# A change to a kernel

A Trainium2 kernel in raw Bass. Each change is traced through the code before it is run; then its result is given, and at the end why.

## The inputs

From the reference program:

~~~python
kernel_name = 'mk_seq_preln_d1_jaxref_r8_b95a69'
~~~

The reference program's inputs, by name, type and shape:

~~~text
L0_attn_x: float32 [4, 512, 128]
L0_attn_ln_g: float32 [128]
L0_attn_ln_b: float32 [128]
L0_attn_W_in: float32 [128, 512]
L0_attn_conv_w: float32 [256, 4]
L0_attn_conv_b: float32 [256]
L0_attn_W_xp: float32 [256, 40]
L0_attn_W_dt: float32 [8, 256]
L0_attn_b_dt: float32 [256]
L0_attn_A_log: float32 [256, 16]
L0_attn_D_param: float32 [256]
L0_attn_W_out: float32 [256, 128]
L0_attn_res_scale: float32 [1]
L0_ffn_t_emb: float32 [4, 128]
L0_ffn_sw1: float32 [128, 256]
L0_ffn_sb1: float32 [256]
L0_ffn_sw3: float32 [128, 256]
L0_ffn_sb3: float32 [256]
L0_ffn_sw2: float32 [256, 128]
L0_ffn_sb2: float32 [128]
L0_ffn_w1: float32 [8, 128, 128]
L0_ffn_b1: float32 [8, 128]
L0_ffn_w2: float32 [8, 128, 128]
L0_ffn_b2: float32 [8, 128]
~~~

## The kernel

This version passes the check below. Parts that the changes do not touch are left out, as marked.

~~~python
import concourse.bass as bass
from concourse import mybir
from contextlib import ExitStack
SEQS, T, D = 4, 512, 128
E, N, R, TAPS = 256, 16, 8, 4
HALF = 2
CH = T // 128
EXPERTS, CLASS = 8, T // 8
HID = 256
VECS = 2 + 5 * HALF + EXPERTS
VECS1 = 2 + 2 * HALF
EPS = 1e-5
KEEP = T + TAPS - 1
PAIRS = N // 2
WARM = 10
UNITS = SEQS * N
DECAYS, DRIVES, HCS, BANKS = 3, 3, 3, 2
LEAD = 2
ON_POOL = ()
VIA_RING = (0, 2, 3)
ROW_DT, ROWS = 2 * N, 2 * N + R
FIRST = {
    "PE": [("warm", 0), ("cols", 0), ("tr1", 0), ("u0a", 0), ("u0b", 0), ("u1a", 0), ("u1b", 0), ("xd", 0),
           ("tr1", 1), ("dt0", 0)],
    "ACT": [("cols", 0), ("tr1", 0), ("a_exp", 0), ("u0", 0), ("u1", 0), ("soft", 0), ("xd", 0), ("sp0", 0), ("exp", 0)],
    "DVE": [("ln1", 0), ("xn", 0), ("w_conv", 0), ("w_xp", 0), ("ln1", 1), ("ln1", 2), ("ln1", 3), ("a_neg", 0),
            ("xn", 1), ("xn", 2), ("xn", 3), ("tr1", 1), ("wdt0", 0)],
    "POOL": [("fac1", 0), ("fac1", 1), ("facr", 0)],
    "SP": [("bc_out", 0)],
}
EARLY = {
    "PE": {0: [("dt1", 0)], 5: [("cols2", 0)], 6: [("tr1", 2)], 8: [("tr1", 3)], 10: [("bias", 0)],
           11: [("z0", 0), ("z1", 0)]},
    "DVE": {5: [("cols2", 0)], 11: [("bias", 0)]},
    "ACT": {1: [("sp1", 0)], 6: [("tr1", 2)], 8: [("tr1", 3), ("xres", 0)], 10: [("xres", 1)], 11: [("z", 0)],
            13: [("xres", 2)], 14: [("xres", 3)]},
    "POOL": {2: [("wdt1", 0)], 13: [("gate0", 0)]}, "SP": {},
}
PROJ = {
    "PE": {0: ["u0a"], 1: ["u0b"], 2: ["u1a"], 3: ["u1b"], 4: ["xd"], 7: ["z0", "z1"], 9: ["dt0", "dt1"]},
# ... lines 41 to 45 left out
FFN = {
# ... lines 47 to 53 left out
LAST = {
# ... lines 55 to 57 left out
    "DVE": [("y1", 3), ("gate1", 3), ("wo", 3), ("ln2", 3), ("bt", 2), ("xn2", 3), ("g0", 3), ("g1", 3), ("bt", 3)],
    "POOL": [("fac2", 3), ("x1b", 3)],
    "SP": [("store", 2), ("store", 3)],
}
SPARE = ("g0", "g1", "eu0", "eu1", "fo")
TAKES = {"u0a": ["u0"], "u1a": ["u1"], "fo0": ["fo"],
         **{s: [s] for s in ("cols", "cols2", "bias", "tr1", "z0", "z1", "xd", "dt0", "dt1", "wo", "tr2", "s0", "s1", "g0",
                             "g1", "eu0", "eu1", "bt")}}
FILLS = {"u0b": ["u0"], "u1b": ["u1"], "fo2": ["fo"], **{s: v for s, v in TAKES.items() if s not in ("u0a", "u1a", "fo0")}}
def on_pool(g):
    return g % PAIRS in ON_POOL
def multiplied(g):
    return sum(on_pool(i) == on_pool(g) for i in range(g + 1))
def added_after(g):
    if on_pool(g):
        return []
    return [g, g - 1] if g % PAIRS and on_pool(g - 1) else [g]
TURN = {g: i for i, g in enumerate(a for g in range(UNITS) for a in added_after(g))}
def order(engine):
    yield from FIRST[engine]
    for u in range(UNITS):
        yield ("unit", u)
        yield from EARLY[engine].get(u, [])
        for c in range(SEQS):
            at = u - N * (c - 1)
            yield from ((s, c) for s in PROJ[engine].get(at, []) if c >= 1)
        for c in range(SEQS):
            yield from ((s, c) for s in FFN[engine].get(u - N * (c + 1), []) if (s, c) != ("gate0", 0))
    yield from LAST[engine]
def numbers(steps, spare=()):
    names = [(name, item[1]) for item in order("PE")
             if item[0] in steps and (item[0] != "tr1" or item[1] in VIA_RING) for name in steps[item[0]]]
    names = [(name, b) for name, b in names if b < SEQS - 1 or name not in spare]
    return {name: u for u, name in enumerate(names)}
def experts_of(j):
    return [(11 * j + 7919 * k) % EXPERTS for k in range(2)]
def classes_of(e):
    first, second = [j for j in range(8) if e in experts_of(j)]
    return slice(first, second + 1, second - first)
def build(nc, x, ln_g, ln_b, W_in, conv_w, conv_b, W_xp, W_dt, b_dt, A_log, D_param, W_out, res_scale,
          sw1, sb1, sw3, sb3, sw2, sb2, w1, b1, w2, b2, route, out):
    f32 = mybir.dt.float32
    ALU, ACT = mybir.AluOpType, mybir.ActivationFunctionType
    USES, FILLED = numbers(TAKES, SPARE), numbers(FILLS)
    bc_scratch = nc.dram_tensor("bc_scratch", (SEQS, N, 2, T), f32, kind="Internal").ap()
    with ExitStack() as ctx:
        def sb(name, shape, dt=f32):
            return ctx.enter_context(nc.sbuf_tensor(name, shape, dt))
        def ps(name, shape):
            return ctx.enter_context(nc.psum_tensor(name, shape, f32))
        def sem(name):
            return ctx.enter_context(nc.semaphore(name))
        ident = sb("ident", [128, 128])
        vec_rows, vec_rows2 = sb("vec_rows", [VECS1, 128]), sb("vec_rows2", [VECS - VECS1, 128])
        cols = sb("cols", [128, VECS])
# ... lines 113 to 117 left out
        xp_in = sb("xp_in", [128, HALF, R + 2 * N])
        w_xp = sb("w_xp", [128, HALF, ROWS])
# ... lines 120 to 128 left out
        k_mhalf, k_one, k_mone = (sb(n, [128, SEQS, CH]) for n in ("k_mhalf", "k_one", "k_mone"))
# ... lines 130 to 132 left out
        both, inv1, scale_r, shift_r, inv2 = (
            sb(n, [128, SEQS, CH]) for n in ("both", "inv1", "scale_r", "shift_r", "inv2"))
# ... lines 135 to 137 left out
        small = sb("small", [ROWS, 2, T])
        dt, wdt = sb("dt", [128, 2, HALF, T]), sb("wdt", [128, 2, HALF, T])
        bcbc = sb("bcbc", [128, N, 2, T])
        drive = sb("drive", [128, DRIVES, 2, T])
        hc = sb("hc", [128, HCS, 2, T])
        h_sb, hcp = (sb(n, [128, 2, T]) for n in ("h_sb", "hcp")) if ON_POOL else (None, None)
# ... lines 144 to 150 left out
        xn = [hs1[:, b].rearrange("p (c d) -> p c d", c=CH) for b in range(2)]
# ... lines 152 to 156 left out
        decay = [ps(f"decay{i}", [128, T]) for i in range(DECAYS)]
# ... lines 158 to 162 left out
        const_ok, pad_ok, conv_ok, xpw_ok = (sem(n) for n in ("const_ok", "pad_ok", "conv_ok", "xpw_ok"))
        a_ok, aneg_ok, e2h_ok, bias_ok, cols_ok = (sem(n) for n in ("a_ok", "aneg_ok", "e2h_ok", "bias_ok", "cols_ok"))
        cols2_ok, early_ok, route_ok = sem("cols2_ok"), sem("early_ok"), sem("route_ok")
        stat1_ok, mv1_ok, fac1_ok, facr_ok, stat2_ok, mv2_ok, fac2_ok, var1_ok = (
            sem(n) for n in ("stat1_ok", "mv1_ok", "fac1_ok", "facr_ok", "stat2_ok", "mv2_ok", "fac2_ok", "var1_ok"))
        pool_chain = sem("pool_chain")
        xn_ok, xres_ok, xnT_ok, u2_ok = (sem(n) for n in ("xn_ok", "xres_ok", "xnT_ok", "u2_ok"))
        small_ok, bc_out = sem("small_ok"), sem("bc_out")
        bcbc_in = [sem(f"bcbc_in{i}") for i in range(PAIRS)]
        dt_ok, wdt_ok = sem("dt_ok"), sem("wdt_ok")
        gz_ok = [sem(f"gz_ok{i}") for i in range(2)]
        filled = sem("filled")
        freed = [sem(f"freed{i}") for i in range(BANKS)]
        decay_ok, drive_ok, scan_ok, hc_ok, hcp_ok, yacc_ok = (
            sem(n) for n in ("decay_ok", "drive_ok", "scan_ok", "hc_ok", "hcp_ok", "yacc_ok"))
        yd_ok, yg_ok, x1_ok, x1b_ok, xn2_ok, xT_ok = (sem(n) for n in ("yd_ok", "yg_ok", "x1_ok", "x1b_ok", "xn2_ok", "xT_ok"))
        hs1_ok, hs_ok, he_ok, fo_ok, res_ok = (sem(n) for n in ("hs1_ok", "hs_ok", "he_ok", "fo_ok", "res_ok"))
        stored = [sem(f"stored{i}") for i in range(2)]
        def tokens(v):
            return v.rearrange("(c p) d -> p c d", c=CH)
        def weigh(eng, on, b, hf):
            eng.wait_ge(dt_ok, 2 * b + hf + 1)
            eng.wait_ge(u2_ok, 2 * (b + 1))
            if b >= 2:
                eng.wait_ge(scan_ok, 2 * (N * (b - 2) + PAIRS * (hf + 1)))
            on.tensor_tensor(out=wdt[:, b % 2, hf], in0=dt[:, b % 2, hf], in1=u2[:, b % 2, hf], op=ALU.mult).then_inc(wdt_ok, 1)
        def gate(eng, on, b, hf):
            eng.wait_ge(yd_ok, 2 * b + hf + 1)
            eng.wait_ge(gz_ok[b % 2], 2 * (b // 2) + hf + 1)
            if b == 0:
                eng.wait_ge(e2h_ok, 1)
            if b >= 1:
                eng.wait_ge(x1_ok, b)
            on.tensor_tensor(out=yg[:, hf, :], in0=yd[:, hf, :], in1=gz[:, b % 2, hf], op=ALU.mult).then_inc(yg_ok, 1)
        def store(eng, b, jj):
            at = slice(64 * jj, 64 * jj + 64)
            eng.dma_start(tokens(out[b])[at], res[at, b % 2]).then_inc(stored[b % 2], 16)
        def drives(g):
            return g + 2
        def product(g):
            return hcp if on_pool(g) else hc[:, (multiplied(g) - 1) % HCS]
        def parts(g):
            b, n = divmod(g, N)
            hf, p = divmod(n, PAIRS)
            return b, hf, p
        block = ctx.enter_context(nc.Block())
        @block.sync
        def _(sp):
            for b in range(SEQS):
                for jj in range(2):
                    sp.dma_start(xin[64 * jj:64 * jj + 64, b], tokens(x[b])[64 * jj:64 * jj + 64]).then_inc(x_in[b], 16)
                if b == 0:
                    sp.dma_start(w_in[:, :], W_in).then_inc(in_w_in, 16)
                    sp.dma_start(taps.rearrange("p e k -> p (e k)"),
                                 conv_w.rearrange("e k -> (e k)").partition_broadcast(128)).then_inc(in_w_in, 16)
            for i, vec in enumerate((D_param, sb1, sb3, b1)):
                src = vec if len(vec.shape) == 2 else vec.rearrange("(h p) -> h p", p=128)
                sp.dma_start(vec_rows2[2 * i:2 * i + src.shape[0], :], src).then_inc(in_vecs2, 16)
            sp.dma_start(bias_rows[0:EXPERTS, :], b2).then_inc(in_w_ffn, 16)
            sp.dma_start(bias_rows[EXPERTS:EXPERTS + 1, :], sb2.rearrange("(o d) -> o d", o=1)).then_inc(in_w_ffn, 16)
            sp.dma_start(route_sb[:, :, :], route).then_inc(in_w_ffn, 16)
            sp.dma_start(w_out[:, :, :], W_out.rearrange("(h p) d -> p h d", p=128)).then_inc(in_w_ffn, 16)
            sp.dma_start(w_s1[:, :], sw1).then_inc(in_w_ffn, 16)
            sp.dma_start(w_s3[:, :], sw3).then_inc(in_w_ffn, 16)
            sp.dma_start(w_s2[:, :, :], sw2.rearrange("(h p) d -> p h d", p=128)).then_inc(in_w_ffn, 16)
            sp.dma_start(w_e1[:, :, :], w1.rearrange("e c h -> c e h")).then_inc(in_w_ffn, 16)
            sp.dma_start(w_e2, w2.rearrange("e h c -> h e c")).then_inc(in_w_ffn, 16)
            sp.dma_start(rs_col[:, :], res_scale.partition_broadcast(128)).then_inc(in_w_ffn, 16)
            def load_bc(b, p):
                if b >= 1:
                    g = N * (b - 1) + PAIRS + p
                    sp.wait_ge(drive_ok, drives(g))
                    sp.wait_ge(hcp_ok if on_pool(g) else hc_ok, multiplied(g))
                sp.dma_start(bcbc[:, 2 * p:2 * p + 2].rearrange("p n k t -> p (n k t)"),
                             bc_scratch[b, 2 * p:2 * p + 2].rearrange("n k t -> (n k t)").partition_broadcast(128))\
                  .then_inc(bcbc_in[p], 16)
            for item in order("SP"):
                if item[0] == "unit":
                    b, hf, p = parts(item[1])
                    if hf == 1 and b < SEQS - 1:
                        load_bc(b + 1, p)
                if item[0] == "bc_out":
                    b = item[1]
                    sp.wait_ge(small_ok, b + 1)
                    sp.dma_start(bc_scratch[b].rearrange("n k t -> (n k) t"), small[0:ROW_DT, b % 2, :]).then_inc(bc_out, 16)
                    sp.wait_ge(bc_out, 16 * (b + 1))
                    if b == 0:
                        for p in range(PAIRS):
                            load_bc(b, p)
                if item[0] == "store":
                    b = item[1]
                    sp.wait_ge(res_ok, b + 1)
                    store(sp, b, 0)
                    if b < SEQS - 1:
                        store(sp, b, 1)
            for i in range(2):
                sp.wait_ge(stored[i], 32 * (SEQS // 2))
        @block.gpsimd
        def _(pool):
            chain, tt = [0], nc.gpsimd.tensor_tensor
            def link(ins):
                chain[0] += 1
                ins.then_inc(pool_chain, 1)
                pool.wait_ge(pool_chain, chain[0])
            pool.dma_start(xp_in[:, :, :], W_xp.rearrange("(h p) r -> p h r", p=128)).then_inc(in_w_mid, 16)
            pool.dma_start(w_dt[ROW_DT:ROWS, :], W_dt).then_inc(in_w_mid, 16)
            pool.dma_start(a_log[:, :, :], A_log.rearrange("(h p) n -> p h n", p=128)).then_inc(in_w_scan, 16)
            nc.gpsimd.memset(k_mhalf[:, :, :], -0.5)
            nc.gpsimd.memset(k_one[:, :, :], 1.0)
            nc.gpsimd.memset(k_mone[:, :, :], -1.0)
            nc.gpsimd.memset(k_eps[:, :, :], EPS)
            link(nc.gpsimd.memset(ident[:, :], 0.0))
            nc.gpsimd.affine_select(out=ident[:, :], in_=ident[:, :], compare_op=ALU.not_equal, fill=1.0, base=0,
                                    pattern=[[-1, 128]], channel_multiplier=1).then_inc(const_ok, 1)
            nc.gpsimd.memset(xnT[:, :, 0:TAPS - 1], 0.0).then_inc(pad_ok, 1)
            def unit(g):
                b, hf, p = parts(g)
                if p == 0:
                    pool.wait_ge(wdt_ok, 2 * b + hf + 1)
                if hf == 0:
                    pool.wait_ge(bcbc_in[p], 16 * (b + 1))
                if g >= DRIVES:
                    pool.wait_ge(scan_ok, 2 * (g - DRIVES + 1))
                nc.gpsimd.tensor_tensor(out=drive[:, g % DRIVES],
                                        in0=wdt[:, b % 2, hf].unsqueeze(1).broadcast_to([128, 2, T]),
                                        in1=bcbc[:, 2 * p:2 * p + 2, 0, :], op=ALU.mult).then_inc(drive_ok, 1)
            def c_multiply(g):
                p = parts(g)[2]
                pool.wait_ge(scan_ok, 2 * (g + 1))
                if multiplied(g) > 1:
                    before = max(i for i in range(g) if on_pool(i))
                    pool.wait_ge(yacc_ok, TURN[before] + 1)
                nc.gpsimd.tensor_tensor(out=hcp[:, :, :], in0=h_sb[:, :, :], in1=bcbc[:, 2 * p:2 * p + 2, 1, :],
                                        op=ALU.mult).then_inc(hcp_ok, 1)
            for item in order("POOL"):
                s, b = item[0], item[1]
                if s == "unit":
                    g = item[1]
                    if g == 0:
                        pool.wait_ge(bcbc_in[0], 16)
                        pool.wait_ge(wdt_ok, 1)
                        for k in range(2):
                            nc.gpsimd.tensor_tensor(out=drive[:, 0, k], in0=wdt[:, 0, 0], in1=bcbc[:, k, 0, :],
                                                    op=ALU.mult).then_inc(drive_ok, 1)
                        for ahead in range(1, LEAD):
                            unit(ahead)
                    if g >= 1 and on_pool(g - 1):
                        c_multiply(g - 1)
                    if g + LEAD < UNITS:
                        unit(g + LEAD)
                elif s == "fac1":
                    seqs = slice(0, 1) if b == 0 else slice(1, SEQS)
                    pool.wait_ge(var1_ok, 2 * seqs.stop)
                    tt(out=both[:, seqs, :], in0=both[:, seqs, :], in1=k_mhalf[:, seqs, :], op=ALU.pow).then_inc(fac1_ok, 1)
                elif s == "facr":
                    link(tt(out=inv1[:, :, :], in0=inv1[:, :, :], in1=k_mhalf[:, :, :], op=ALU.pow))
                    tt(out=scale_r[:, :, :], in0=inv1[:, :, :], in1=k_one[:, :, :], op=ALU.add)
                    link(tt(out=shift_r[:, :, :], in0=inv1[:, :, :], in1=mv1[:, :, :, 0], op=ALU.mult))
                    tt(out=shift_r[:, :, :], in0=shift_r[:, :, :], in1=k_mone[:, :, :], op=ALU.mult).then_inc(facr_ok, 1)
                elif s in ("wdt0", "wdt1"):
                    weigh(pool, nc.gpsimd, b, int(s[-1]))
                elif s in ("gate0", "gate1"):
                    gate(pool, nc.gpsimd, b, int(s[-1]))
                elif s == "fac2":
                    pool.wait_ge(mv2_ok, CH * (b + 1))
                    link(tt(out=inv2[:, b, :], in0=mv2[:, b, :, 1], in1=k_eps[:, b, :], op=ALU.add))
                    link(tt(out=inv2[:, b, :], in0=inv2[:, b, :], in1=k_mhalf[:, b, :], op=ALU.pow))
                    link(tt(out=shift2[:, b, :], in0=inv2[:, b, :], in1=mv2[:, b, :, 0], op=ALU.mult))
                    tt(out=shift2[:, b, :], in0=shift2[:, b, :], in1=k_mone[:, b, :], op=ALU.mult).then_inc(fac2_ok, 1)
                elif s == "x1b":
                    if b == 0:
                        pool.wait_ge(bias_ok, 1)
                    if b >= 1:
                        pool.wait_ge(res_ok, b)
                    tt(out=x1b[:, :, :], in0=x1[:, :, :], in1=bias_tok[:, :].unsqueeze(1).broadcast_to([128, CH, D]), op=ALU.add).then_inc(x1b_ok, 1)
        @block.scalar
        def _(act):
            fn = nc.scalar.activation
            for i, vec in enumerate((ln_g, ln_b, conv_b, b_dt)):
                row = i if i < 2 else 2 * i - 2
                src = vec.rearrange("(h p) -> h p", p=128)
                act.dma_start(vec_rows[row:row + src.shape[0], :], src).then_inc(in_vecs, 16)
            def full(step, b):
                act.wait_ge(filled, FILLED[step, b] + 1)
                if (step, b) not in USES:
                    return spare[step], None
                u = USES[step, b]
                return bank[u % BANKS], u % BANKS
            def free(k):
                if k is not None:
                    act.sem_inc(freed[k], 1)
            def exp_set():
                nc.scalar.preload_act_table_set("exp_and_others")
            def decay_row(r):
                g, k = divmod(r, 2)
                b, hf, p = parts(g)
                n = 2 * p + k
                if p == 0:
                    act.wait_ge(dt_ok, 2 * b + hf + 1)
                if r >= DECAYS:
                    act.wait_ge(scan_ok, r - DECAYS + 1)
                fn(decay[r % DECAYS][:, :], dt[:, b % 2, hf, :], ACT.Exp, scale=a_neg[:, hf, n:n + 1]).then_inc(decay_ok, 1)
            def silu_u(hf, b):
                m, k = full(f"u{hf}", b)
                if b >= 2:
                    act.wait_ge(yd_ok, 2 * (b - 1))
                fn(u2[:, b % 2, hf], m[:, :], ACT.Silu, bias=cb_col[:, hf:hf + 1]).then_inc(u2_ok, 1)
                act.wait_ge(u2_ok, 2 * b + hf + 1)
                act.sem_inc(freed[k], 1)
            def silu_z(hf, b):
                m, k = full(f"z{hf}", b)
                if b >= 2:
                    act.wait_ge(yg_ok, 2 * (b - 1))
                fn(gz[:, b % 2, hf], m[:, :], ACT.Silu).then_inc(gz_ok[b % 2], 1)
                act.wait_ge(gz_ok[b % 2], 2 * (b // 2) + hf + 1)
                act.sem_inc(freed[k], 1)
            def softplus(hf, b):
                m, k = full(f"dt{hf}", b)
                fn(dt[:, b % 2, hf], m[:, :], ACT.Softplus, bias=dtb_col[:, hf:hf + 1]).then_inc(dt_ok, 1)
                act.wait_ge(dt_ok, 2 * b + hf + 1)
                act.sem_inc(freed[k], 1)
            def silu_set():
                nc.scalar.preload_act_table_set("silu_and_others")
            def softplus_set():
                nc.scalar.preload_act_table_set("softplus")
# ... lines 388 to 496 left out
        def _(pe):
            mm = nc.tensor.matmul
            def by_class(v):
                return v.rearrange("p (i j) -> p j i", j=8)
            def take(step, b):
                if (step, b) not in USES:
                    return spare[step]
                u = USES[step, b]
                if u >= BANKS:
                    pe.wait_ge(freed[u % BANKS], u // BANKS)
                return bank[u % BANKS]
            def taken(step, b):
                return bank[USES[step, b] % BANKS] if (step, b) in USES else spare[step]
# ... lines 510 to 523 left out
            for item in order("PE"):
# ... lines 525 to 535 left out
                elif s == "warm":
                    pe.wait_ge(const_ok, 1)
                    for i in range(WARM):
                        mm(yacc[:, 0:128], ident[:, :], ident[:, :], start=True, stop=True)
                elif s == "cols":
                    pe.wait_ge(in_vecs, 16 * 4)
                    nc.tensor.transpose(take(s, b)[:, 0:VECS1], vec_rows[:, :], ident[0:VECS1, 0:VECS1]).then_inc(filled, 1)
                elif s == "cols2":
                    pe.wait_ge(in_vecs2, 16 * 4)
                    rows = VECS - VECS1
                    nc.tensor.transpose(take(s, b)[:, 0:rows], vec_rows2[:, :], ident[0:rows, 0:rows]).then_inc(filled, 1)
                elif s == "bias":
                    pe.wait_ge(in_w_ffn, 16 * 10)
                    m = take(s, b)
                    pe.wait_ge(route_ok, 1)
                    mm(m[:, 0:D], route_i[:, :, :].rearrange("e i j -> e (i j)"), bias_rows[:, :],
                       start=True, stop=True).then_inc(filled, 1)
                elif s == "tr1":
                    m = take(s, b) if b in VIA_RING else yacc
                    pe.wait_ge(xn_ok, b + 1)
                    for c in range(CH):
                        ins = nc.tensor.transpose(m[:, c * 128:(c + 1) * 128], xn[b][:, c, :], ident[:, :])
                    ins.then_inc(filled if b in VIA_RING else early_ok, 1)
                elif s in ("u0a", "u0b", "u1a", "u1b"):
                    hf = int(s[1])
                    m = take(s[:2], b) if s[2] == "a" else taken(s[:2], b)
                    if s == "u0a":
                        if b == 0:
                            pe.wait_ge(pad_ok, 1)
                        pe.wait_ge(xnT_ok, b + 1)
                    for k in ((0, 1) if s[2] == "a" else (2, 3)):
                        if b == 0 and hf == 0:
                            pe.wait_ge(conv_ok, k + 1)
                        ins = mm(m[:, :], w_conv[:, k, hf * 128:(hf + 1) * 128], xnT[:, b, k:k + T],
                                 start=(k == 0), stop=(k == TAPS - 1))
                    if s[2] == "b":
                        ins.then_inc(filled, 1)
                elif s in ("z0", "z1"):
                    m = take(s, b)
                    hf = int(s[1])
                    mm(m[:, :], w_in[:, E + hf * 128:E + (hf + 1) * 128], xnT[:, b, TAPS - 1:],
                       start=True, stop=True).then_inc(filled, 1)
                elif s == "xd":
                    m = take(s, b)
                    if b == 0:
                        pe.wait_ge(xpw_ok, 3 * HALF)
                    pe.wait_ge(u2_ok, 2 * (b + 1))
                    for hf in range(HALF):
                        ins = mm(m[0:ROWS, :], w_xp[:, hf, :], u2[:, b % 2, hf], start=(hf == 0), stop=(hf == 1))
                    ins.then_inc(filled, 1)
                elif s in ("dt0", "dt1"):
                    m = take(s, b)
                    hf = int(s[-1])
                    pe.wait_ge(small_ok, b + 1)
                    mm(m[:, :], w_dt[ROW_DT:ROWS, hf * 128:(hf + 1) * 128], small[ROW_DT:ROWS, b % 2],
                       start=True, stop=True).then_inc(filled, 1)
                elif s == "wo":
                    m = take(s, b)
                    pe.wait_ge(yg_ok, 2 * (b + 1))
                    for c in range(CH):
                        for hf in range(HALF):
                            ins = mm(m[:, c * D:(c + 1) * D], yg[:, hf, c * 128:(c + 1) * 128], w_out[:, hf, :],
                                     start=(hf == 0), stop=(hf == 1))
                    ins.then_inc(filled, 1)
                elif s == "tr2":
                    m = take(s, b)
                    pe.wait_ge(xn2_ok, CH * (b + 1))
                    for c in range(CH):
                        ins = nc.tensor.transpose(m[:, c * 128:(c + 1) * 128], xn2[:, c, :], ident[:, :])
                    ins.then_inc(filled, 1)
                elif s in ("s0", "s1", "g0", "g1"):
                    m = take(s, b)
                    hf = int(s[1])
                    pe.wait_ge(xT_ok, b + 1)
                    w = w_s1 if s[0] == "s" else w_s3
                    mm(m[:, :], w[:, hf * 128:(hf + 1) * 128], xT[:, :], start=True, stop=True).then_inc(filled, 1)
                elif s in ("eu0", "eu1"):
                    m = take(s, b)
                    for i in range(4):
                        e = 4 * int(s[2]) + i
                        ins = mm(m[:, i * 128:(i + 1) * 128].rearrange("p (k i) -> p k i", k=2), w_e1[:, e, :],
                                 by_class(xT[:, :])[:, classes_of(e), :], start=True, stop=True)
                    ins.then_inc(filled, 1)
                elif s == "fo0":
                    m = take("fo", b)
                    for hf in range(HALF):
                        pe.wait_ge(hs_ok, 2 * b + hf + 1)
                        mm(m[:, :], w_s2[:, hf, :], hs1[:, hf], start=(hf == 0), stop=False)
                elif s in ("fo1", "fo2"):
                    m = taken("fo", b)
                    part = int(s[2])
                    pe.wait_ge(he_ok, 2 * b + part)
                    if b == 0:
                        pe.wait_ge(e2h_ok, 1)
                    for e in range(4 * part - 4, 4 * part):
                        ins = mm(by_class(m[:, :])[:, classes_of(e), :], w_e2h[:, e, :],
                                 he[:, e, :].rearrange("p (k i) -> p k i", k=2), start=False, stop=(e == EXPERTS - 1))
                    if s == "fo2":
                        ins.then_inc(filled, 1)
                elif s == "bt":
                    m = take(s, b)
                    pe.wait_ge(fo_ok, b + 1)
                    for c in range(CH):
                        ins = nc.tensor.transpose(m[:, c * 128:(c + 1) * 128], fo[:, c * 128:(c + 1) * 128], ident[:, :])
                    ins.then_inc(filled, 1)
        @block.vector
        def _(dve):
            v = nc.vector
            def full(step, b):
                dve.wait_ge(filled, FILLED[step, b] + 1)
                if (step, b) not in USES:
                    return spare[step], None
                u = USES[step, b]
                return bank[u % BANKS], u % BANKS
            def free(k):
                if k is not None:
                    dve.sem_inc(freed[k], 1)
            def stats(src, stat, mv, stat_ok, mv_ok, b):
                for c in range(CH):
                    v.bn_stats(out=stat[:, b, c, :], in_=src[:, c, :]).then_inc(stat_ok, 1)
                for c in range(CH):
                    dve.wait_ge(stat_ok, CH * b + c + 1)
                    v.bn_aggr(out=mv[:, b, c, :], in_=stat[:, b, c, :]).then_inc(mv_ok, 1)
                dve.wait_ge(mv_ok, CH * (b + 1))
            for item in order("DVE"):
                s, b = item[0], item[1]
                if s == "unit":
                    g = item[1]
                    b, hf, p = parts(g)
                    if multiplied(g) > 1:
                        dve.wait_ge(hcp_ok if on_pool(g) else hc_ok, multiplied(g) - 1)
                    if g > 0:
                        dve.wait_ge(drive_ok, drives(g))
                    for k in range(2):
                        r = 2 * g + k
                        dve.wait_ge(decay_ok, r + 1)
                        if g == 0:
                            dve.wait_ge(drive_ok, k + 1)
                        v.tensor_tensor_scan((h_sb if on_pool(g) else h)[:, k], decay[r % DECAYS][:, :], drive[:, g % DRIVES, k], 0.0,
                                             ALU.mult, ALU.add).then_inc(scan_ok, 1)
                    if on_pool(g):
                        continue
                    dve.wait_ge(scan_ok, 2 * g + 2)
                    if hf == 0:
                        dve.wait_ge(bcbc_in[p], 16 * (b + 1))
                    if multiplied(g) > HCS:
                        before = max(i for i in range(g) if not on_pool(i) and multiplied(i) == multiplied(g) - HCS)
                        dve.wait_ge(yacc_ok, TURN[before] + 1)
                    if g == UNITS - 1:
                        for k in range(2):
                            v.tensor_tensor(out=product(g)[:, k], in0=h[:, k], in1=bcbc[:, 2 * p + k, 1, :],
                                            op=ALU.mult).then_inc(hc_ok, 1)
                    else:
                        v.tensor_tensor(out=product(g), in0=h[:, :, :], in1=bcbc[:, 2 * p:2 * p + 2, 1, :],
                                        op=ALU.mult).then_inc(hc_ok, 1)
                elif s == "ln1":
                    dve.wait_ge(x_in[b], 32)
                    stats(xin[:, b], stat1, mv1, stat1_ok, mv1_ok, b)
                    v.tensor_scalar(both[:, b, :], mv1[:, b, :, 1], 1.0 + EPS, EPS * EPS, ALU.mult, ALU.add).then_inc(var1_ok, 1)
                    v.tensor_scalar(inv1[:, b, :], mv1[:, b, :, 1], EPS, None, ALU.add).then_inc(var1_ok, 1)
                elif s == "w_conv":
                    dve.wait_ge(in_w_in, 32)
                    for k in range(TAPS):
                        v.tensor_tensor(out=w_conv[:, k, :], in0=w_in[:, 0:E], in1=taps[:, :, k],
                                        op=ALU.mult).then_inc(conv_ok, 1)
                elif s == "w_xp":
                    dve.wait_ge(in_w_mid, 32)
                    for hf in range(HALF):
                        rows = w_xp[:, hf, 0:ROW_DT].rearrange("p (n k) -> p n k", k=2)
                        v.tensor_copy(rows[:, :, 0], xp_in[:, hf, R:R + N]).then_inc(xpw_ok, 1)
                        v.tensor_copy(rows[:, :, 1], xp_in[:, hf, R + N:R + 2 * N]).then_inc(xpw_ok, 1)
                        v.tensor_copy(w_xp[:, hf, ROW_DT:ROWS], xp_in[:, hf, 0:R]).then_inc(xpw_ok, 1)
                elif s == "a_neg":
                    dve.wait_ge(a_ok, 1)
                    v.tensor_scalar(a_neg[:, :, :], a_exp[:, :, :], -1.0, None, ALU.mult).then_inc(aneg_ok, 1)
                elif s == "cols2":
                    dve.wait_ge(in_w_ffn, 16 * 10)
# ... lines 713 to 715 left out
                    m, k = full(s, b)
                    v.tensor_copy(cols[:, VECS1:VECS], m[:, 0:VECS - VECS1]).then_inc(cols2_ok, 1)
                    dve.wait_ge(cols2_ok, 1)
                    dve.sem_inc(freed[k], 1)
# ... lines 720 to 725 left out
                elif s == "tr1":
                    dve.wait_ge(cols_ok, 1)
                    dve.wait_ge(early_ok, b)
                    v.tensor_scalar(xnT[:, b, TAPS - 1:], yacc[:, :], g_col, b_col, ALU.mult, ALU.add).then_inc(xnT_ok, 1)
                elif s == "xn2":
                    dve.wait_ge(fac2_ok, b + 1)
                    if b >= 1:
                        dve.wait_ge(xT_ok, b)
                    for c in range(CH):
                        v.tensor_scalar(xn2[:, c, :], x1[:, c, :], mv2[:, b, c, 0:1], inv2[:, b, c:c + 1],
                                        ALU.subtract, ALU.mult).then_inc(xn2_ok, 1)
                elif s == "bias":
                    m, k = full(s, b)
                    v.tensor_copy(bias_tok[:, :], m[:, 0:D]).then_inc(bias_ok, 1)
                    dve.wait_ge(bias_ok, 1)
                    dve.sem_inc(freed[k], 1)
                    v.tensor_scalar(w_e2h[:, :, :], w_e2, 0.5, None, ALU.mult).then_inc(e2h_ok, 1)
                elif s == "wdt0":
                    weigh(dve, v, b, 0)
                elif s in ("y0", "y1"):
                    hf = int(s[-1])
                    q = 2 * b + hf
                    dve.wait_ge(yacc_ok, PAIRS * (q + 1))
                    if b == 0:
                        dve.wait_ge(cols2_ok, 1)
                    if q >= 2:
                        dve.wait_ge(yg_ok, q - 1)
                    v.scalar_tensor_tensor(out=yd[:, hf], in0=u2[:, b % 2, hf], scalar=d_col[:, hf:hf + 1], in1=yacc[:, :],
                                           op0=ALU.mult, op1=ALU.add).then_inc(yd_ok, 1)
                elif s == "gate1":
                    gate(dve, v, b, 1)
                elif s == "wo":
                    m, k = full(s, b)
                    dve.wait_ge(xres_ok, CH * (b + 1))
                    if b >= 1:
                        dve.wait_ge(xn2_ok, CH * b)
                        dve.wait_ge(x1b_ok, b)
                    v.scalar_tensor_tensor(out=x1[:, :, :].rearrange("p c d -> p (c d)"), in0=m[:, :], scalar=rs_col[:, :],
                                           in1=xin[:, b].rearrange("p c d -> p (c d)"),
                                           op0=ALU.mult, op1=ALU.add).then_inc(x1_ok, 1)
                    dve.wait_ge(x1_ok, b + 1)
                    dve.sem_inc(freed[k], 1)
                elif s == "ln2":
                    stats(x1, stat2, mv2, stat2_ok, mv2_ok, b)
                elif s in ("g0", "g1"):
                    m, k = full(s, b)
                    hf = int(s[1])
                    dve.wait_ge(hs1_ok, 2 * b + hf + 1)
                    v.scalar_tensor_tensor(out=hs1[:, hf], in0=m[:, :], scalar=sb3_col[:, hf:hf + 1], in1=hs1[:, hf],
                                           op0=ALU.add, op1=ALU.mult).then_inc(hs_ok, 1)
                    dve.wait_ge(hs_ok, 2 * b + hf + 1)
                    free(k)
                elif s == "bt":
                    m, k = full(s, b)
                    dve.wait_ge(x1b_ok, b + 1)
                    if b >= 2:
                        dve.wait_ge(stored[b % 2], 32 * (b // 2))
                    v.scalar_tensor_tensor(out=res[:, b % 2].rearrange("p c d -> p (c d)"), in0=m[:, :], scalar=0.5,
                                           in1=x1b[:, :, :].rearrange("p c d -> p (c d)"),
                                           op0=ALU.mult, op1=ALU.add).then_inc(res_ok, 1)
                    dve.wait_ge(res_ok, b + 1)
                    dve.sem_inc(freed[k], 1)
_INS = ['L0_attn_x', 'L0_attn_ln_g', 'L0_attn_ln_b', 'L0_attn_W_in', 'L0_attn_conv_w', 'L0_attn_conv_b',
# ... lines 789 to 791 left out
def kernel(**inputs):
# ... lines 793 to 798 left out
    for name in _INS:
        a = _np.ascontiguousarray(inputs[name])
        arrays[f"in_{name}_dram"] = a
        args.append(nc.dram_tensor(f"in_{name}_dram", a.shape, _mybir.dt.from_np(a.dtype), kind="ExternalInput").ap())
# ... lines 803 to 809 left out
    args.append(nc.dram_tensor("route_dram", route.shape, _mybir.dt.float32, kind="ExternalInput").ap())
    args.append(nc.dram_tensor("out_0_dram", (SEQS, T, D), _mybir.dt.float32, kind="ExternalOutput").ap())
# ... lines 812 to 815 left out
~~~

## The check

Each version is built for the chip and then run in the instruction-level simulator with its race detector on. The run must end, and the outputs must be finite and agree with the reference within bounds. A version can fail by a data race, a semaphore race, a deadlock, NaN or inf, wrong values, a read of memory that it has not written, or a refusal by the build. The simulator fills memory that was never written with NaN and refuses most reads of bytes that still belong to an earlier tile.

## Change 1, to the kernel above

~~~diff
--- before.py
+++ after.py
@@ -21,17 +21,17 @@
 ROW_DT, ROWS = 2 * N, 2 * N + R
 FIRST = {
     "PE": [("warm", 0), ("cols", 0), ("tr1", 0), ("u0a", 0), ("u0b", 0), ("u1a", 0), ("u1b", 0), ("xd", 0),
-           ("tr1", 1), ("dt0", 0)],
+           ("dt0", 0), ("row0", 0), ("row1", 0), ("row2", 0), ("row3", 0), ("tr1", 1)],
     "ACT": [("cols", 0), ("tr1", 0), ("a_exp", 0), ("u0", 0), ("u1", 0), ("soft", 0), ("xd", 0), ("sp0", 0), ("exp", 0)],
     "DVE": [("ln1", 0), ("xn", 0), ("w_conv", 0), ("w_xp", 0), ("ln1", 1), ("ln1", 2), ("ln1", 3), ("a_neg", 0),
-            ("xn", 1), ("xn", 2), ("xn", 3), ("tr1", 1), ("wdt0", 0)],
+            ("xn", 1), ("xn", 2), ("xn", 3), ("wdt0", 0), ("drive", 0)],
     "POOL": [("fac1", 0), ("fac1", 1), ("facr", 0)],
     "SP": [("bc_out", 0)],
 }
 EARLY = {
     "PE": {0: [("dt1", 0)], 5: [("cols2", 0)], 6: [("tr1", 2)], 8: [("tr1", 3)], 10: [("bias", 0)],
            11: [("z0", 0), ("z1", 0)]},
-    "DVE": {5: [("cols2", 0)], 11: [("bias", 0)]},
+    "DVE": {0: [("tr1", 1)], 5: [("cols2", 0)], 11: [("bias", 0)]},
     "ACT": {1: [("sp1", 0)], 6: [("tr1", 2)], 8: [("tr1", 3), ("xres", 0)], 10: [("xres", 1)], 11: [("z", 0)],
             13: [("xres", 2)], 14: [("xres", 3)]},
     "POOL": {2: [("wdt1", 0)], 13: [("gate0", 0)]}, "SP": {},
@@ -61,7 +61,7 @@
 }
 SPARE = ("g0", "g1", "eu0", "eu1", "fo")
 TAKES = {"u0a": ["u0"], "u1a": ["u1"], "fo0": ["fo"],
-         **{s: [s] for s in ("cols", "cols2", "bias", "tr1", "z0", "z1", "xd", "dt0", "dt1", "wo", "tr2", "s0", "s1", "g0",
+         **{s: [s] for s in ("cols", "cols2", "bias", "tr1", "z0", "z1", "xd", "dt0", "dt1", "row0", "row1", "row2", "row3", "wo", "tr2", "s0", "s1", "g0",
                              "g1", "eu0", "eu1", "bt")}}
 FILLS = {"u0b": ["u0"], "u1b": ["u1"], "fo2": ["fo"], **{s: v for s, v in TAKES.items() if s not in ("u0a", "u1a", "fo0")}}
 def on_pool(g):
@@ -99,7 +99,7 @@
     f32 = mybir.dt.float32
     ALU, ACT = mybir.AluOpType, mybir.ActivationFunctionType
     USES, FILLED = numbers(TAKES, SPARE), numbers(FILLS)
-    bc_scratch = nc.dram_tensor("bc_scratch", (SEQS, N, 2, T), f32, kind="Internal").ap()
+    bc_scratch = nc.dram_tensor("bc_scratch", (SEQS, 2, N, T), f32, kind="Internal").ap()
     with ExitStack() as ctx:
         def sb(name, shape, dt=f32):
             return ctx.enter_context(nc.sbuf_tensor(name, shape, dt))
@@ -168,7 +168,7 @@
         pool_chain = sem("pool_chain")
         xn_ok, xres_ok, xnT_ok, u2_ok = (sem(n) for n in ("xn_ok", "xres_ok", "xnT_ok", "u2_ok"))
         small_ok, bc_out = sem("small_ok"), sem("bc_out")
-        bcbc_in = [sem(f"bcbc_in{i}") for i in range(PAIRS)]
+        b_in, c_in = ([sem(f"{n}_in{i}") for i in range(PAIRS)] for n in ("b", "c"))
         dt_ok, wdt_ok = sem("dt_ok"), sem("wdt_ok")
         gz_ok = [sem(f"gz_ok{i}") for i in range(2)]
         filled = sem("filled")
@@ -233,9 +233,9 @@
                     g = N * (b - 1) + PAIRS + p
                     sp.wait_ge(drive_ok, drives(g))
                     sp.wait_ge(hcp_ok if on_pool(g) else hc_ok, multiplied(g))
-                sp.dma_start(bcbc[:, 2 * p:2 * p + 2].rearrange("p n k t -> p (n k t)"),
-                             bc_scratch[b, 2 * p:2 * p + 2].rearrange("n k t -> (n k t)").partition_broadcast(128))\
-                  .then_inc(bcbc_in[p], 16)
+                for k, loaded in enumerate((b_in[p], c_in[p])):
+                    sp.dma_start(bcbc[:, 2 * p:2 * p + 2, k, :],
+                                 bc_scratch[b, k, 2 * p:2 * p + 2].partition_broadcast(128)).then_inc(loaded, 16)
             for item in order("SP"):
                 if item[0] == "unit":
                     b, hf, p = parts(item[1])
@@ -244,10 +244,10 @@
                 if item[0] == "bc_out":
                     b = item[1]
                     sp.wait_ge(small_ok, b + 1)
-                    sp.dma_start(bc_scratch[b].rearrange("n k t -> (n k) t"), small[0:ROW_DT, b % 2, :]).then_inc(bc_out, 16)
+                    sp.dma_start(bc_scratch[b].rearrange("k n t -> (k n) t"), small[0:ROW_DT, b % 2, :]).then_inc(bc_out, 16)
                     sp.wait_ge(bc_out, 16 * (b + 1))
                     if b == 0:
-                        for p in range(PAIRS):
+                        for p in (*range(1, PAIRS), 0):
                             load_bc(b, p)
                 if item[0] == "store":
                     b = item[1]
@@ -277,10 +277,10 @@
             nc.gpsimd.memset(xnT[:, :, 0:TAPS - 1], 0.0).then_inc(pad_ok, 1)
             def unit(g):
                 b, hf, p = parts(g)
-                if p == 0:
+                if p == 0 or g == 1:
                     pool.wait_ge(wdt_ok, 2 * b + hf + 1)
                 if hf == 0:
-                    pool.wait_ge(bcbc_in[p], 16 * (b + 1))
+                    pool.wait_ge(b_in[p], 16 * (b + 1))
                 if g >= DRIVES:
                     pool.wait_ge(scan_ok, 2 * (g - DRIVES + 1))
                 nc.gpsimd.tensor_tensor(out=drive[:, g % DRIVES],
@@ -299,11 +299,6 @@
                 if s == "unit":
                     g = item[1]
                     if g == 0:
-                        pool.wait_ge(bcbc_in[0], 16)
-                        pool.wait_ge(wdt_ok, 1)
-                        for k in range(2):
-                            nc.gpsimd.tensor_tensor(out=drive[:, 0, k], in0=wdt[:, 0, 0], in1=bcbc[:, k, 0, :],
-                                                    op=ALU.mult).then_inc(drive_ok, 1)
                         for ahead in range(1, LEAD):
                             unit(ahead)
                     if g >= 1 and on_pool(g - 1):
@@ -326,6 +321,9 @@
                 elif s == "fac2":
                     pool.wait_ge(mv2_ok, CH * (b + 1))
                     link(tt(out=inv2[:, b, :], in0=mv2[:, b, :, 1], in1=k_eps[:, b, :], op=ALU.add))
+                    if b == SEQS - 1:
+                        tt(out=inv2[:, b, :], in0=inv2[:, b, :], in1=k_mhalf[:, b, :], op=ALU.pow).then_inc(fac2_ok, 1)
+                        continue
                     link(tt(out=inv2[:, b, :], in0=inv2[:, b, :], in1=k_mhalf[:, b, :], op=ALU.pow))
                     link(tt(out=shift2[:, b, :], in0=inv2[:, b, :], in1=mv2[:, b, :, 0], op=ALU.mult))
                     tt(out=shift2[:, b, :], in0=shift2[:, b, :], in1=k_mone[:, b, :], op=ALU.mult).then_inc(fac2_ok, 1)
@@ -334,6 +332,8 @@
                         pool.wait_ge(bias_ok, 1)
                     if b >= 1:
                         pool.wait_ge(res_ok, b)
+                    if b == SEQS - 1:
+                        pool.wait_ge(xn2_ok, CH * SEQS)
                     tt(out=x1b[:, :, :], in0=x1[:, :, :], in1=bias_tok[:, :].unsqueeze(1).broadcast_to([128, CH, D]), op=ALU.add).then_inc(x1b_ok, 1)
         @block.scalar
         def _(act):
@@ -578,7 +578,7 @@
                 elif s == "xd":
                     m = take(s, b)
                     if b == 0:
-                        pe.wait_ge(xpw_ok, 3 * HALF)
+                        pe.wait_ge(xpw_ok, 2 * HALF)
                     pe.wait_ge(u2_ok, 2 * (b + 1))
                     for hf in range(HALF):
                         ins = mm(m[0:ROWS, :], w_xp[:, hf, :], u2[:, b % 2, hf], start=(hf == 0), stop=(hf == 1))
@@ -588,6 +588,11 @@
                     hf = int(s[-1])
                     pe.wait_ge(small_ok, b + 1)
                     mm(m[:, :], w_dt[ROW_DT:ROWS, hf * 128:(hf + 1) * 128], small[ROW_DT:ROWS, b % 2],
+                       start=True, stop=True).then_inc(filled, 1)
+                elif s in ("row0", "row1", "row2", "row3"):
+                    m = take(s, b)
+                    q = (0, 1, N, N + 1)[int(s[3])]
+                    mm(m[:, :], ident[0:ROW_DT, q:q + 1].broadcast_to([ROW_DT, 128]), small[0:ROW_DT, 0, :],
                        start=True, stop=True).then_inc(filled, 1)
                 elif s == "wo":
                     m = take(s, b)
@@ -619,7 +624,11 @@
                 elif s == "fo0":
                     m = take("fo", b)
                     for hf in range(HALF):
-                        pe.wait_ge(hs_ok, 2 * b + hf + 1)
+                        u = USES.get((f"g{hf}", b))
+                        if u is None:
+                            pe.wait_ge(hs_ok, hf + 1)
+                        else:
+                            pe.wait_ge(freed[u % BANKS], u // BANKS + 1)
                         mm(m[:, :], w_s2[:, hf, :], hs1[:, hf], start=(hf == 0), stop=False)
                 elif s in ("fo1", "fo2"):
                     m = taken("fo", b)
@@ -671,13 +680,21 @@
                         dve.wait_ge(decay_ok, r + 1)
                         if g == 0:
                             dve.wait_ge(drive_ok, k + 1)
-                        v.tensor_tensor_scan((h_sb if on_pool(g) else h)[:, k], decay[r % DECAYS][:, :], drive[:, g % DRIVES, k], 0.0,
+                        first = hc[:, HCS - 1] if g == 0 else h
+                        v.tensor_tensor_scan((h_sb if on_pool(g) else first)[:, k], decay[r % DECAYS][:, :], drive[:, g % DRIVES, k], 0.0,
                                              ALU.mult, ALU.add).then_inc(scan_ok, 1)
                     if on_pool(g):
                         continue
                     dve.wait_ge(scan_ok, 2 * g + 2)
+                    if g == 0:
+                        for k in range(2):
+                            m, j = full(f"row{2 + k}", 0)
+                            v.tensor_tensor(out=product(g)[:, k], in0=first[:, k], in1=m[:, :], op=ALU.mult).then_inc(freed[j], 1)
+                        dve.wait_ge(freed[j], USES["row3", 0] // BANKS + 1)
+                        dve.sem_inc(hc_ok, 1)
+                        continue
                     if hf == 0:
-                        dve.wait_ge(bcbc_in[p], 16 * (b + 1))
+                        dve.wait_ge(c_in[p], 16 * (b + 1))
                     if multiplied(g) > HCS:
                         before = max(i for i in range(g) if not on_pool(i) and multiplied(i) == multiplied(g) - HCS)
                         dve.wait_ge(yacc_ok, TURN[before] + 1)
@@ -701,9 +718,7 @@
                 elif s == "w_xp":
                     dve.wait_ge(in_w_mid, 32)
                     for hf in range(HALF):
-                        rows = w_xp[:, hf, 0:ROW_DT].rearrange("p (n k) -> p n k", k=2)
-                        v.tensor_copy(rows[:, :, 0], xp_in[:, hf, R:R + N]).then_inc(xpw_ok, 1)
-                        v.tensor_copy(rows[:, :, 1], xp_in[:, hf, R + N:R + 2 * N]).then_inc(xpw_ok, 1)
+                        v.tensor_copy(w_xp[:, hf, 0:ROW_DT], xp_in[:, hf, R:R + 2 * N]).then_inc(xpw_ok, 1)
                         v.tensor_copy(w_xp[:, hf, ROW_DT:ROWS], xp_in[:, hf, 0:R]).then_inc(xpw_ok, 1)
                 elif s == "a_neg":
                     dve.wait_ge(a_ok, 1)
@@ -742,6 +757,13 @@
                     v.tensor_scalar(w_e2h[:, :, :], w_e2, 0.5, None, ALU.mult).then_inc(e2h_ok, 1)
                 elif s == "wdt0":
                     weigh(dve, v, b, 0)
+                elif s == "drive":
+                    dve.wait_ge(wdt_ok, 1)
+                    for k in range(2):
+                        m, j = full(f"row{k}", 0)
+                        v.tensor_tensor(out=drive[:, 0, k], in0=wdt[:, 0, 0], in1=m[:, :], op=ALU.mult).then_inc(drive_ok, 1)
+                        dve.wait_ge(drive_ok, k + 1)
+                        dve.sem_inc(freed[j], 1)
                 elif s in ("y0", "y1"):
                     hf = int(s[-1])
                     q = 2 * b + hf
@@ -772,9 +794,8 @@
                     hf = int(s[1])
                     dve.wait_ge(hs1_ok, 2 * b + hf + 1)
                     v.scalar_tensor_tensor(out=hs1[:, hf], in0=m[:, :], scalar=sb3_col[:, hf:hf + 1], in1=hs1[:, hf],
-                                           op0=ALU.add, op1=ALU.mult).then_inc(hs_ok, 1)
-                    dve.wait_ge(hs_ok, 2 * b + hf + 1)
-                    free(k)
+                                           op0=ALU.add, op1=ALU.mult)\
+                     .then_inc(hs_ok if k is None else freed[k], 1)
                 elif s == "bt":
                     m, k = full(s, b)
                     dve.wait_ge(x1b_ok, b + 1)
~~~

### Trace

1. The hunks in order.
- FIRST and EARLY: PE gains row0 to row3 after dt0, with tr1(1) after them. DVE gains ("drive", 0), and its tr1(1) moves behind unit 0.
- TAKES and FILLS: four new ring names.
- `bc_scratch` goes from (n, k) to (k, n) layout.
- `bcbc_in[p]` splits into `b_in[p]` and `c_in[p]`. `load_bc` issues two DMAs, and for b=0 in the order p = 1..7, 0.
- Pool `unit`: a wdt_ok wait for g == 1, and a wait on `b_in`. The Pool block that built drive slot 0 is removed, with its waits on `bcbc_in[0]` and `wdt_ok`.
- `fac2` shortens for b=3, and `x1b` gains an xn2_ok wait.
- PE: xpw_ok threshold 4, row matmuls into the ring, and fo0 waits on `freed`.
- DVE unit 0: scans into `hc[:, 2]` and multiplies by row2 and row3. `w_xp[:, hf, 0:ROW_DT]` is one contiguous copy per half. The new "drive" step increments drive_ok and freed. g0/g1 signal freed or hs_ok.

2. Ring numbers. PE takes cols=0, tr1(0)=1, u0=2, u1=3, xd=4, dt0=5, row0=6, row1=7, row2=8, row3=9, dt1=10, cols2=11. With BANKS=2, row0 waits freed[0]>=3 (uses 0, 2, 4) and row1 waits freed[1]>=3 (uses 1, 3, 5). row2 waits freed[0]>=4, which `dve.sem_inc(freed[j], 1)` supplies after row0. row3 waits freed[1]>=4, after row1. dt1 waits freed[0]>=5, supplied by the row2 product. FILLED agrees: row0 to row3 are 6 to 9, dt1 is 10, and tr1(1) uses early_ok. The numbers are consistent.

3. Could this order deadlock? PE finishes row3 before tr1(1) and unit 0. DVE runs xn(1..3), wdt0, drive, unit 0, then tr1(1). Unit 0 needs decays from ACT and rows 2 and 3, all issued earlier. PE's u0a(1), after unit 0, waits xnT_ok>=2 from DVE tr1(1), which needs only early_ok>=1. The PE unit body and its wait for yacc are left out. No cycle appears in the printed lines.

4. Are the row values right? `w_xp[:, hf, 0:ROW_DT]` copies `xp_in[:, hf, R:R + 2 * N]`, so small rows 0..15 are B and 16..31 are C. q is 0, 1, 16, 17: B0, B1, C0, C1. The stationary operand is an identity column with step 0 over 128 columns, K=32 from partition 0, so each output partition is the wanted row of small. `"k n t -> (k n) t"` and `bc_scratch[b, k, 2 * p:2 * p + 2]` match that layout. The source [2, 512] broadcast gives [128, 2, 512], the destination's shape. xpw_ok receives 2 increments per half, 4 in all. small_ok>=1 is waited for by dt0 before the rows. The output is 512 fp32 in one bank.

5. Unit 0's temporary state. `first` is hc[:, 2], and the product goes to hc[:, 0]. hc[:, 2] is next written by the product of unit 2, after unit 1 waits hc_ok>=1. In the product loop j ends as bank 1, and the wait is freed[1] >= 9//2+1 = 5, i.e. uses 1, 3, 5, 7, 9. Use 11 cannot increment before PE itself sees 5. VectorE is strict FIFO, so the first product precedes the second. This closes.

6. Who increments drive_ok now? DVE: `v.tensor_tensor(out=drive[:, 0, k], ...).then_inc(drive_ok, 1)` for k=0, 1. Pool: `unit(1)` and `unit(2)`, each with `.then_inc(drive_ok, 1)`. The DVE step waits `dve.wait_ge(drive_ok, k + 1)`, i.e. 1 and then 2, after each write.
Is Pool's first increment ordered behind those waits? unit(1) has p=1, hf=0. It waits wdt_ok>=1, which DVE's wdt0 supplies before "drive", and b_in[1]>=16, which follows small_ok, bc_out and a DMA. It skips the scan_ok wait since 1 < DRIVES. None of these depends on the DVE drive multiply, on filled for row0, or on the wait itself. unit(2) adds only b_in[2]. So Pool's unit(1) increment may arrive first, making drive_ok 1 while DVE's k=0 multiply is still running. The wait for 1 can be met by either engine's increment.
The consequence: `sem_inc(freed[j], 1)` could then release row0's bank while it is still read, and PE's row2 matmul would write it. Before the change every drive_ok increment came from Pool, in program order.

7. Do the later waits on drive_ok repair that? Unit 0 waits again for 1 and 2, and unit 1 for `drives(1)` = 3. The k=0 and k=1 waits have passed by then. They cannot order Pool's increment behind the earlier waits. The usual delay of the DRAM round trip makes the bad arrival unlikely in time, but it is no ordering.

8. The removed waits on pair 0. `pool.wait_ge(bcbc_in[0], 16)` is gone, and Pool never calls unit(0). At g=8, parts gives b=0, hf=1, p=0. Pool waits wdt_ok>=2 and scan_ok>=12, but `if hf == 0` skips b_in[0]. It reads `bcbc[:, 0:2, 0, :]`. On DVE, g=0 leaves by `continue` before `dve.wait_ge(c_in[p], ...)`, and g=8 has hf=1, so `c_in[0]` is skipped too, then bcbc[:, 0:2, 1] is read.
Could another wait cover these? Pool waited b_in[1..7]>=16, but pair 0's DMAs are issued after all of those, and DMA completion is not FIFO per issuing engine, as the Trainium skill's "DMA: Bandwidth & Descriptors" states. The first wait on b_in[0] is at g=16 for 32. So the DMA write of pair 0 has no ordering with both reads at g=8: a data race, later than step 6.

9. g0/g1 and fo0. For b<3 DVE increments freed[k] on the instruction, and PE fo0 waits freed[u%2] >= u//2+1, the count that includes this use. For b=3 there is no ring use: hs_ok gets 1 and 2 and fo0 waits hf+1. Counts agree.

10. fac2(3) stops at inv2. DVE's xn2 takes mv2 and inv2 and no shift2. x1b(3) waits xn2_ok>=16. DVE xn2(3) comes before bt(3) and depends on fac2_ok>=4, issued earlier on Pool. No cycle.

11. xnT_ok is incremented by ACT and DVE. PE passes xnT_ok>=2 in u0a(1) after unit 0 and only later issues tr1(2), whose filled mark precedes ACT's increment. That one is ordered, unlike drive_ok.

12. Weighing. No value, shape or legality fault was found. Two ordering faults stand: drive_ok, incremented by two unordered engines around a wait for 1 or 2, and the pair 0 reads at g=8 with no DMA wait. Both are missing orders on every schedule, and the drive_ok one is met before unit 0, eight units earlier. The forecast is a semaphore race on drive_ok, with the bcbc data race as the second candidate.

Verdict before the run: it fails with a semaphore race (chance of passing: 4 in 100).

### Result

The version failed with a semaphore race.

~~~text
SemaphoreRace: Pool (I-240) increments semaphore 161:drive_ok from 2 to 3 and is not ordered after DVE (I-1826)'s wait for it >= 1, which can be met by DVE (I-1824) (incremented it to 1) and also by this update: on hardware the wait may pass after either.
~~~

## Trying a fix

Steps 6 and 7 found this: Pool (I-240), unit(1)'s increment of drive_ok from 2 to 3, is unordered after DVE (I-1826)'s wait for 1, which I-1824 should meet. Pool must first see both DVE increments. Step 8's pair 0 reads at g=8 need their DMA waits restored.

~~~diff
--- before.py
+++ after.py
@@ -280,5 +280,5 @@
                 if p == 0 or g == 1:
                     pool.wait_ge(wdt_ok, 2 * b + hf + 1)
-                if hf == 0:
+                if hf == 0 or g == PAIRS:
                     pool.wait_ge(b_in[p], 16 * (b + 1))
                 if g >= DRIVES:
@@ -300,4 +300,5 @@
                     g = item[1]
                     if g == 0:
+                        pool.wait_ge(drive_ok, 2)
                         for ahead in range(1, LEAD):
                             unit(ahead)
@@ -694,5 +695,5 @@
                         dve.sem_inc(hc_ok, 1)
                         continue
-                    if hf == 0:
+                    if hf == 0 or g == PAIRS:
                         dve.wait_ge(c_in[p], 16 * (b + 1))
                     if multiplied(g) > HCS:
~~~

Pool's increments now follow both DVE increments, so no wait for 1 or 2 can count them. The DVE drive step needs nothing from unit(1), so no cycle forms. At g=8 both readers wait for 16, and the reload follows them through drive_ok and hc_ok. The remaining risk is DVE tr1(1) reading yacc after unit 0, since PE's unit body and any wait there are left out. Chance of passing: 74 in 100.

The patched version passed the check.

The run confirms that the three hunks together pass; it was not made on a chip. Neither the wait for 2 nor the `g == PAIRS` waits were tested alone. The patch closes the fault. The data alone do not need the added order, since `unit(1)` writes `drive[:, 1]` and DVE writes `drive[:, 0]`; the count that Pool and DVE share in `drive_ok` does. The forecast's yacc risk rested on left-out lines, and the check reported nothing there.

## Why change 1 failed

The rule is in the message: a wait must not be meetable by a different, unordered increment. An increment that the wait did not count is safe once it follows the wait or the increments that the wait counted. Before the change, Pool's program order supplied that.

A chip could be harmed (not run). With Pool first, `dve.sem_inc(freed[j], 1)` could release row0's bank during its read, and PE's row2 matmul could write it. The Trainium skill's "PSUM — Partial Sum Buffer" states that a TensorE write and a VectorE read of one bank and quadrant at the same time raise an error and can return wrong data.

The trace in hindsight. Step 6 decided it, and step 7 rightly found that later waits do not repair it.

Step 2 is false in "cols2=11". After dt1=10, the order at unit 0 yields u0a(1), so u0(1)=11, u1(1)=12, xd(1)=13 and cols2=14. The row and dt1 numbers stand.

Step 3 says that DVE tr1(1) "needs only early_ok>=1", but the code also has `dve.wait_ge(cols_ok, 1)` there. The run reported no deadlock.

Step 11's ACT increment of `xnT_ok` rests on left-out lines.

The second fault, in step 8, was not reported by the failing run. The patched version restores the `b_in[0]` and `c_in[0]` waits for 16 at g = 8, so no run shows what the check says of their absence.

To carry over. When a change moves some increments of a counting semaphore to a second engine, check for each wait on it whether the other engine's increment could arrive first. When a step that held the first wait on a DMA is removed, find the next read of that buffer and its wait.
